# A change to a kernel

A Trainium2 kernel in Tile for eight cores. Each change is traced through the code before it is run; then its result is given, and at the end why.

## The inputs

From the reference program:

~~~python
kernel_name = 'mk_adaln_d1_jaxref_r8_56bee1'
~~~

The reference program's inputs, by name, type and shape, before any split over the cores:

~~~text
L0_attn_x: bfloat16 [1, 2048, 256]
L0_attn_q_w: bfloat16 [256, 256]
L0_attn_k_w: bfloat16 [256, 256]
L0_attn_v_w: bfloat16 [256, 256]
L0_attn_g_w: bfloat16 [256, 256]
L0_attn_out_w: bfloat16 [256, 256]
L0_attn_fc1_w: bfloat16 [256, 1024]
L0_attn_fc1_b: bfloat16 [1024]
L0_attn_fc2_w: bfloat16 [1024, 256]
L0_attn_fc2_b: bfloat16 [256]
L0_attn_retn_norm_w: bfloat16 [256]
L0_attn_final_norm_w: bfloat16 [256]
L0_ffn_gate_w: bfloat16 [16, 256]
L0_ffn_expert_gate_up: bfloat16 [16, 352, 256]
L0_ffn_expert_down: bfloat16 [16, 256, 176]
L0_ffn_shared_gate_up: bfloat16 [1408, 256]
L0_ffn_shared_down: bfloat16 [256, 704]
L0_ffn_shared_gate_vec: bfloat16 [1, 256]
L0_c: bfloat16 [1, 256]
L0_wmod: bfloat16 [256, 1536]
~~~

## The kernel

This version passes the check below.

~~~python
import contextlib
import numpy as np
import ml_dtypes
import concourse.bass as bass
import concourse.tile as tile
from concourse import mybir
AF = mybir.ActivationFunctionType
ALU = mybir.AluOpType
AX = mybir.AxisListType
BF = mybir.dt.bfloat16
F32 = mybir.dt.float32
ALL8 = ("core_a", "core_b", "hbm")
GROUPS = [list(range(8))]
H, DH, T, EPS = 16, 16, 256, 1e-5
def input_shard_spec():
    return {
        "L0_attn_x": (None, ALL8, None),
        "L0_ffn_expert_gate_up": (ALL8, None, None),
        "L0_ffn_expert_down": (ALL8, None, None),
        "L0_ffn_shared_down": (None, ALL8),
    }
def _constants():
    bf = ml_dtypes.bfloat16
    gam = 1.0 - 2.0 ** (-5.0 - np.arange(H, dtype=np.float64))
    angle = 1.0 / 10000.0 ** np.linspace(0.0, 1.0, DH // 2)
    angle = np.concatenate([angle, angle])
    pos = np.arange(2048, dtype=np.float64)
    cos = np.cos(pos[:, None] * angle)
    sin = np.sin(pos[:, None] * angle)
    sgn = np.where(np.arange(DH) < DH // 2, -1.0, 1.0)
    loc = pos % T
    vdec = 0.25 * gam[None, :] ** (-loc[:, None])
    s = (1.0 - gam[None, :] ** (pos[:, None] + 1)) / (1.0 - gam[None, :])
    invf2 = s * gam[None, :] ** (-2.0 * loc[:, None]) / 16.0
    def shard(t):
        return np.ascontiguousarray(t.reshape(8, 2, 128, 32).transpose(0, 2, 1, 3).reshape(8, 128, 64))
    tab = shard(np.concatenate([vdec, invf2], axis=1)).astype(np.float32)
    cs = shard(np.concatenate([cos, sin * sgn], axis=1)).astype(bf).view(np.float32)
    ws = np.zeros((8, 128, 256))
    for r in range(8):
        for rp in range(r):
            for h in range(H):
                for d in range(DH):
                    ws[r, rp * 16 + d, (h // 8) * 128 + (h % 8) * 16 + d] = gam[h] ** (T * (r - rp))
    mine = np.concatenate([tab, cs, np.ascontiguousarray(ws.astype(bf)).view(np.float32)], axis=2)
    ident = np.eye(128)
    causal = (np.arange(128)[None, :] >= np.arange(128)[:, None]).astype(np.float64)
    bd = np.zeros((128, 136))
    for h in range(8):
        bd[h * 16:(h + 1) * 16, h * 17:(h + 1) * 17] = 1.0
    common = np.ascontiguousarray(np.concatenate([ident, causal, bd], axis=1).astype(bf)).view(np.float32)
    qm = np.zeros((128, 2), np.float32)
    par = (np.arange(128) // 16) % 2
    qm[:, 0] = par == 0
    qm[:, 1] = par == 1
    common = np.concatenate([common, qm], axis=1)
    return (np.ascontiguousarray(mine), np.ascontiguousarray(common))
def kernel(tc, ins, outs):
    with tc.manual_schedule():
        _body(tc, ins, outs)
def _body(tc, ins, outs):
    nc = tc.nc
    out = outs[0]
    mine_np, common_np = _constants()
    mine_d = nc.inline_tensor(mine_np, name="c_mine")
    common_d = nc.inline_tensor(common_np, name="c_common")
    def I(n):
        return ins[n]
    def row(n):
        return I(n).rearrange("(a n) -> a n", a=1)
    with tc.sbuf_pool(name="w", bufs=1) as P, tc.sbuf_pool(name="t2", bufs=2) as P2, \
            tc.sbuf_pool(name="t8", bufs=16) as P8, tc.tile_pool(name="dr", bufs=1, space=bass.MemoryType.DRAM) as PD, \
            tc.psum_pool(name="ptp", bufs=2) as PT, tc.psum_pool(name="pmm", bufs=4) as PM, \
            tc.psum_pool(name="pacc", bufs=2) as PA, contextlib.ExitStack() as stack:
        def psT(shape, name, dt=BF):
            return PT.tile(shape, dt, name=name, tag="tp")
        def psM(shape, name):
            return PM.tile(shape, F32, name=name, tag="mm")
        def psA(shape, name):
            return PA.tile(shape, F32, name=name, tag="acc")
        def load(eng, dst, src):
            return eng.dma_start(out=dst, in_=src)
        TT, TS, STT = nc.vector.tensor_tensor, nc.vector.tensor_scalar, nc.vector.scalar_tensor_tensor
        ACT = nc.scalar.activation
        MM = nc.tensor.matmul
        PLT = nc.gpsimd.tensor_tensor
        I32 = mybir.dt.int32
        R2 = range(2)
        def after(b, a):
            tc.add_manual_dep(b.ins, a.ins.name, mybir.DependencyInfo(mybir.DependencyClass.NoSync, mybir.DependencyReason.DATA),
                              reason="order")
        wz = P.tile([128, 512], BF, name="wz")
        nc.vector.memset(wz[:], 0.0)
        ones = P.tile([128, 128], BF, name="ones")
        nc.vector.memset(ones[:], 1.0)
        rows = P.tile([1, 768], BF, name="rows")
        x = P.tile([128, 2, 256], BF, name="x")
        load(nc.sync, x[:], I("L0_attn_x")[0].rearrange("(i p) e -> p i e", p=128))
        load(nc.scalar, rows[:, 0:256], I("L0_c")[:, :])
        load(nc.gpsimd, rows[:, 256:512], row("L0_attn_retn_norm_w"))
        load(nc.gpsimd, rows[:, 512:768], row("L0_attn_final_norm_w"))
        nc.scalar.preload_act_table(AF.Silu)
        wmod = P.tile([128, 2, 1536], BF, name="wmod")
        wm = I("L0_wmod").rearrange("(k p) n -> p k n", p=128)
        load(nc.sync, wmod[:, :, 0:512], wm[:, :, 0:512])
        common = P.tile([128, 198], F32, name="common")
        load(nc.sync, common[:], common_d[:, :])
        cb16 = common[:, 0:196].bitcast(BF)
        ident, causal, bdm = cb16[:, 0:128], cb16[:, 128:256], cb16[:, 256:392]
        qm = common[:, 196:198]
        w4 = P.tile([128, 2, 1024], BF, name="w4")
        for n, nm in enumerate(["q", "k", "v", "g"]):
            load(nc.sync, w4[:, :, n * 256:(n + 1) * 256], I("L0_attn_%s_w" % nm).rearrange("(k p) n -> p k n", p=128))
        pid = nc.sync.partition_id()
        cm = P.tile([128, 224], F32, name="cm")
        load(nc.sync, cm[:], mine_d[bass.ds(pid, 1)].rearrange("a p c -> (a p) c"))
        tab = cm[:, 0:64].rearrange("p (i c) -> p i c", i=2)
        cs = cm[:, 64:96].bitcast(BF).rearrange("p (i c) -> p i c", i=2)
        ws = cm[:, 96:224].bitcast(BF)
        egu = I("L0_ffn_expert_gate_up").rearrange("e (g f) h -> (e g) f h", g=2)
        guA = P.tile([128, 4, 256], BF, name="guA")
        load(nc.sync, guA[:], egu[:, 0:128, :].rearrange("q f h -> f q h"))
        guB = P.tile([96, 2, 256], BF, name="guB")
        for e in R2:
            load(nc.sync, guB[48 * e:48 * e + 48], egu[2 * e:2 * e + 2, 128:176, :].rearrange("g f h -> f g h"))
        shg = P.tile([88, 2, 256], BF, name="shg")
        load(nc.sync, shg[:], I("L0_ffn_shared_gate_up").rearrange("(g f) h -> f g h", g=2)[bass.ds(pid * 88, 88)])
        load(nc.sync, wmod[:, :, 512:1536], wm[:, :, 512:1536])
        wout = P.tile([128, 2, 256], BF, name="wout")
        load(nc.sync, wout[:], I("L0_attn_out_w").rearrange("(k p) n -> p k n", p=128))
        fc1 = P.tile([128, 2, 1024], BF, name="fc1")
        load(nc.sync, fc1[:], I("L0_attn_fc1_w").rearrange("(k p) n -> p k n", p=128))
        fc2 = P.tile([128, 8, 256], BF, name="fc2")
        dn = P.tile([128, 4, 176], BF, name="dn")
        shd = P.tile([128, 2, 88], BF, name="shd")
        b1r = P.tile([128, 1024], BF, name="b1r")
        nc.gpsimd.memset(b1r[:], 0.0)
        b2r = P.tile([1, 256], BF, name="b2r")
        gw = P.tile([17, 256], BF, name="gw")
        def late_loads():
            load(nc.gpsimd, b1r[0:1], row("L0_attn_fc1_b"))
            load(nc.gpsimd, dn[:], I("L0_ffn_expert_down").rearrange("e (b p) i -> p (e b) i", p=128))
            load(nc.gpsimd, shd[:], I("L0_ffn_shared_down").rearrange("(b p) i -> p b i", p=128))
            load(nc.gpsimd, b2r[:], row("L0_attn_fc2_b"))
            load(nc.gpsimd, gw[0:16], I("L0_ffn_gate_w")[:, :])
            load(nc.gpsimd, gw[16:17], I("L0_ffn_shared_gate_vec")[:, :])
        mhalf = P.tile([128, 2], F32, name="mhalf")
        nc.vector.memset(mhalf[:], -0.5)
        tiny = P.tile([128, 1], F32, name="tiny")
        nc.vector.memset(tiny[:], 1e-30)
        h0 = P.tile([128, 2, 257], F32, name="h0")
        nc.vector.memset(h0[:, :, 256:257], float(16.0 * np.sqrt(EPS)))
        x1s = P.tile([128, 2, 257], F32, name="x1s")
        nc.vector.memset(x1s[:, :, 256:257], float(16.0 * np.sqrt(EPS)))
        r8 = P.tile([128, 2, 8], F32, name="r8")
        nc.vector.memset(r8[:], -3.0e38)
        mine2 = P.tile([96, 2, 256], BF, name="mine2")
        nc.vector.memset(mine2[64:96, 1, :], 0.0)
        mine = P.tile([128, 4, 448], BF, name="mine")
        nc.vector.memset(mine[:, :, 440:448], 0.0)
        dummy = psM([128, 512], "dummy")
        for j in range(5):
            MM(dummy[:], lhsT=wz[:, 0:128], rhs=wz[:], start=True, stop=True)
        sall = P.tile([128, 272], BF, name="sall")
        wall = P.tile([128, 8, 4, 448], BF, name="wall")
        dall = P.tile([128, 8, 512], BF, name="dall")
        rall = P.tile([128, 6, 512], BF, name="rall")
        every = [P.tile([128, 8, 256], BF, name="every")]
        ev1 = [P.tile([128, 8, 128], BF, name="ev%d" % i) for i in R2]
        cc = stack.enter_context(tc.collective(
            replica_groups=GROUPS, shared_outs=[sall[:], wall[:], dall[:], rall[:], every[0][:], ev1[0][:], ev1[1][:]], sems=8))
        def transpose2(p, src):
            for k in R2:
                nc.tensor.transpose(p[:, k, :], src[:, k * 128:(k + 1) * 128], ident)
        PC = nc.vector.tensor_copy
        mv = P.tile([128, 2, 2], F32, name="mv1")
        sts = [P2.tile([128, 6], F32, name="l1st") for i in R2]
        for i in R2:
            nc.vector.bn_stats(sts[i][:], x[:, i, :])
        for i in R2:
            nc.vector.bn_aggr(mv[:, i, :], sts[i][:])
        ve = P.tile([128, 2], F32, name="ve1")
        TS(ve[:], mv[:, :, 1], EPS, None, op0=ALU.add)
        rs1 = P.tile([128, 2], F32, name="rs1")
        PLT(rs1[:], ve[:], mhalf[:], op=ALU.pow)
        late_loads()
        pcb = psM([128, 2, 128], "pcb")
        for k in R2:
            MM(pcb[:, k, :], lhsT=rows[:, k * 128:(k + 1) * 128], rhs=ones[0:1], start=(k == 0), stop=(k == 1), skip_group_check=True)
        scb = P.tile([128, 2, 128], BF, name="scb")
        ACT(scb[:], pcb[:], AF.Silu)
        dummy = psM([128, 512], "dummy")
        for j in range(3):
            MM(dummy[:], lhsT=wz[:, 0:128], rhs=wz[:], start=True, stop=True)
        xh = P.tile([128, 2, 256], BF, name="xh")
        for i in R2:
            TS(xh[:, i, :], x[:, i, :], mv[:, i, 0:1], rs1[:, i:i + 1], op0=ALU.subtract, op1=ALU.mult)
        pc = psM([128, 8], "modc")
        for n in range(4):
            for k in R2:
                MM(pc[:, n:n + 1], lhsT=wmod[:, k, n * 128:(n + 1) * 128], rhs=scb[:, k, 0:1],
                   start=(n == 0 and k == 0), stop=False, skip_group_check=True)
        for n in range(4):
            MM(pc[:, 4 + n:5 + n], lhsT=rows[:, 256 + n * 128:384 + n * 128], rhs=ones[0:1, 0:1], start=False, stop=(n == 3),
               skip_group_check=True)
        xts = []
        for i in R2:
            p = psT([128, 2, 128], "xhT")
            transpose2(p, xh[:, i, :])
            xts.append(p)
        pr = psM([128, 512], "modr")
        for k in R2:
            MM(pr[:], lhsT=scb[:, k, :], rhs=wmod[:, k, 0:512], start=(k == 0), stop=(k == 1))
        mc = P.tile([128, 8], F32, name="mc")
        PC(mc[:], pc[:])
        ab = P.tile([128, 4], F32, name="ab")
        STT(ab[:, 0:2], mc[:, 2:4], 1.0, mc[:, 4:6], op0=ALU.add, op1=ALU.mult)
        TT(ab[:, 2:4], mc[:, 0:2], mc[:, 4:6], op=ALU.mult)
        hT = P.tile([128, 2, 2, 128], BF, name="hT")
        qkb = P.tile([128, 2, 32, 2, 8], BF, name="qkb")
        qk = P.tile([128, 2, 512], BF, name="qk")
        vv = P.tile([128, 2, 16, 17], BF, name="vv")
        sg = P.tile([128, 2, 256], BF, name="sg")
        rst = P.tile([128, 2], F32, name="rst")
        rsq = P.tile([128, 2], F32, name="rsq")
        ss1 = P.tile([128, 2], F32, name="ss1")
        invf = P.tile([128, 2, 16], F32, name="invf")
        pqk, pvg = [], []
        for k in R2:
            TS(hT[:, 0, k, :], xts[0][:, k, :], ab[:, k:k + 1], ab[:, 2 + k:3 + k], op0=ALU.mult, op1=ALU.add)
            ACT(hT[:, 1, k, :], xts[1][:, k, :], AF.Identity, bias=ab[:, 2 + k:3 + k], scale=ab[:, k:k + 1])
        for i in R2:
            pq = psA([128, 512], "pqk")
            for k in R2:
                MM(pq[:], lhsT=hT[:, i, k, :], rhs=w4[:, k, 0:512], start=(k == 0), stop=(k == 1))
            pqk.append(pq)
        for i in R2:
            pv = psM([128, 512], "pvg")
            for k in R2:
                MM(pv[:], lhsT=hT[:, i, k, :], rhs=w4[:, k, 512:1024], start=(k == 0), stop=(k == 1))
            pvg.append(pv)
        def mod_s(i):
            STT(h0[:, i, 0:256], pr[:, 256:512], 1.0, xh[:, i, :], op0=ALU.add, op1=ALU.mult)
        def mod_a(i):
            TT(h0[:, i, 0:256], h0[:, i, 0:256], pr[:, 0:256], op=ALU.add)
        def evac_qk(i):
            nc.scalar.copy(qkb[:, i], pqk[i][:].rearrange("p (h j a) -> p h a j", h=32, a=2))
        def rms1(i):
            junk = P2.tile([128, 257], BF, name="junk")
            ACT(junk[:], h0[:, i, :], AF.Square, scale=1.0 / 16.0, accum_out=ss1[:, i:i + 1])
            PLT(rst[:, i:i + 1], ss1[:, i:i + 1], mhalf[:, 0:1], op=ALU.pow)
            nc.gpsimd.tensor_scalar(vv[:, i, :, 16], tab[:, i, 0:16], rst[:, i:i + 1], None, op0=ALU.mult)
        def rotary(i):
            q4 = qkb[:, i]
            m1 = P2.tile([128, 32, 16], BF, name="m1")
            m2 = P2.tile([128, 32, 2, 8], BF, name="m2")
            TT(m1[:], q4.rearrange("p h a j -> p h (a j)"), cs[:, i, 0:16].unsqueeze(1).to_broadcast([128, 32, 16]), op=ALU.mult)
            for par in R2:
                TT(m2[:, :, par, :], q4[:, :, 1 - par, :],
                   cs[:, i, 16 + par * 8:24 + par * 8].unsqueeze(1).to_broadcast([128, 32, 8]), op=ALU.mult)
            yield
            nc.vector.reciprocal(rsq[:, i:i + 1], ss1[:, i:i + 1])
            TT(qk[:, i, :], m1[:].rearrange("p h d -> p (h d)"), m2[:].rearrange("p h a j -> p (h a j)"), op=ALU.add)
            vdr = P2.tile([128, 16], F32, name="vdr")
            TS(vdr[:], tab[:, i, 0:16], rsq[:, i:i + 1], None, op0=ALU.mult)
            yield
            TT(vv[:, i, :, 0:16], pvg[i][:, 0:256].rearrange("p (h d) -> p h d", d=16),
               vdr[:].unsqueeze(2).to_broadcast([128, 16, 16]), op=ALU.mult)
            yield
        def silu_g(i):
            ACT(sg[:, i, :], pvg[i][:, 256:512], AF.Silu, scale=rst[:, i:i + 1])
        def wide(k, g):
            pt = psT([128, 448], "wT")
            for e in R2:
                nc.tensor.transpose(pt[:, e * 128:(e + 1) * 128], guA[:, 2 * e + g, k * 128:(k + 1) * 128], ident)
            nc.tensor.transpose(pt[:, 256:352], guB[:, g, k * 128:(k + 1) * 128], ident[0:96, 0:96])
            nc.tensor.transpose(pt[:, 352:440], shg[:, g, k * 128:(k + 1) * 128], ident[0:88, 0:88])
            return pt
        def wide_out(k, g, pt):
            nc.scalar.copy(mine[:, k * 2 + g, 0:440], pt[:, 0:440])
        evac_qk(0)
        mod_s(0)
        mod_a(0)
        mod_s(1)
        rms1(0)
        evac_qk(1)
        rot = [rotary(0), rotary(1)]
        next(rot[0])
        mod_a(1)
        silu_g(0)
        rms1(1)
        for i in R2:
            nc.gpsimd.tensor_scalar(invf[:, i, :], tab[:, i, 16:32], ss1[:, i:i + 1], None, op0=ALU.mult)
        next(rot[0])
        next(rot[0])
        next(rot[1])
        next(rot[1])
        pS = psA([16, 16, 17], "pS")
        qeos = [P2.tile([128, 2, 2, 128], BF, name="qeo") for i in R2]
        kTs = [P2.tile([128, 2, 128], BF, name="kT") for i in R2]
        As = [P2.tile([128, 4, 2, 2, 128], BF, name="A") for i in R2]
        po = [None, None]
        def state(i):
            for h in range(16):
                MM(pS[:, h, :], lhsT=qk[:, i, 256 + h * 16:272 + h * 16], rhs=vv[:, i, h, :],
                   start=(i == 0 and h == 0), stop=(i == 1 and h == 15), skip_group_check=True)
        def qkT(i):
            pt = psT([128, 4, 128], "qkT")
            for b in range(4):
                nc.tensor.transpose(pt[:, b, :], qk[:, i, b * 128:(b + 1) * 128], ident)
            return pt
        def score_mm(i, pr_):
            psc = psM([128, 2, 2, 128], "psc")
            for hf in R2:
                MM(psc[:, hf], lhsT=kTs[i][32 * pr_:32 * pr_ + 32, hf, :], rhs=qeos[i][32 * pr_:32 * pr_ + 32, hf, :, :],
                   start=(hf == 0), stop=(hf == 1), tile_position=(32 * pr_, 0), skip_group_check=True)
            return psc
        def score(i, pr_, eng):
            mask(i, pr_, eng, score_mm(i, pr_))
        def mask(i, pr_, eng, psc):
            A = As[i]
            if eng == "v":
                TT(A[:, pr_].rearrange("p a b c -> p (a b) c"), psc[:].rearrange("p a b c -> p (a b) c"),
                   causal.unsqueeze(1).to_broadcast([128, 4, 128]), op=ALU.mult)
            else:
                araw = P2.tile([128, 4, 128], BF, name="araw")
                nc.scalar.copy(araw[:], psc[:].rearrange("p a b c -> p (a b) c"))
                nc.gpsimd.affine_select(A[:, pr_].rearrange("p a b c -> p (a b) c"), araw[:], pattern=[[0, 4], [1, 128]],
                                        compare_op=ALU.is_ge, fill=0.0, base=0, channel_multiplier=-1)
        def av(i, pr_):
            if po[i] is None:
                po[i] = psA([128, 16, 17], "po")
            for hf in R2:
                for par in R2:
                    h = hf * 8 + pr_ * 2 + par
                    MM(po[i][:, h, :], lhsT=As[i][:, pr_, hf, par, :], rhs=vv[:, i, h, :], start=(pr_ == 0 and hf == 0 and par == 0),
                       stop=False, skip_group_check=True)
        def carry(i, st, last):
            for hf in R2:
                dst = po[i][:, hf * 8:hf * 8 + 8, :].rearrange("p h c -> p (h c)")
                for par in R2:
                    MM(dst, lhsT=qeos[i][:, hf, par, :], rhs=st[:, hf, :], start=False, stop=last and hf == 1 and par == 1,
                       skip_group_check=True)
        def warm(n, ps=None):
            d = psT([128, 512], "warm", F32) if ps is None else ps([128, 512], "warm")
            for j in range(n):
                MM(d[:], lhsT=wz[:, 0:128], rhs=wz[:], start=True, stop=True)
        TSQ = lambda i, a, pt: TS(qeos[i][:, :, a, :], pt[:, 0:2, :], qm[:, a:a + 1], None, op0=ALU.mult)
        ASQ = lambda i, a, pt: ACT(qeos[i][:, :, a, :], pt[:, 0:2, :], AF.Copy, scale=qm[:, a:a + 1])
        pt = qkT(0)
        nc.scalar.copy(kTs[0][:], pt[:, 2:4, :])
        ASQ(0, 0, pt)
        ASQ(0, 1, pt)
        silu_g(1)
        next(rot[1])
        state(0)
        p00 = score_mm(0, 0)
        p01 = score_mm(0, 1)
        p02 = score_mm(0, 2)
        mask(0, 0, "v", p00)
        mask(0, 1, "a", p01)
        pt = qkT(1)
        state(1)
        nc.scalar.copy(kTs[1][:], pt[:, 2:4, :])
        ASQ(1, 0, pt)
        ASQ(1, 1, pt)
        smine = P.tile([16, 272], BF, name="smine")
        PC(smine[:], pS[:].rearrange("p h c -> p (h c)"))
        nc.vector.memset(fc2[:, 0, 0:1], 0.0)
        inc = cc.remote_dma_broadcast_einops(sall[:], smine[:], remote_sem=cc.sems[0], repeat="R p f -> S (R p) f")
        cc.wait_inc(cc.sems[0], inc, acquire=[sall[:]])
        load(nc.sync, fc2[:], I("L0_attn_fc2_w").rearrange("(k p) n -> p k n", p=128))
        mask(0, 2, "v", p02)
        score(0, 3, "a")
        score(1, 0, "v")
        score(1, 1, "a")
        pc2 = psT([128, 6], "modc2", F32)
        for n, blk in enumerate([6, 7, 8, 9, 10, 11]):
            for k in R2:
                MM(pc2[:, n:n + 1], lhsT=wmod[:, k, blk * 128:(blk + 1) * 128], rhs=scb[:, k, 0:1],
                   start=(n == 0 and k == 0), stop=(n == 5 and k == 1), skip_group_check=True)
        av(0, 0)
        mc2 = P.tile([128, 6], F32, name="mc2")
        PC(mc2[:], pc2[:])
        av(0, 2)
        av(0, 1)
        bd0 = P.tile([128, 2, 136], BF, name="bd0")
        pb = psT([128, 2, 136], "pbd0", F32)
        for hf in R2:
            MM(pb[:, hf, :], lhsT=qk[:, 0, 256 + hf * 128:384 + hf * 128],
               rhs=vv[:, 0, hf * 8:hf * 8 + 8, :].rearrange("p h c -> p (h c)"), start=(hf == 0), stop=(hf == 1), skip_group_check=True)
        TT(bd0[:], pb[:], bdm.unsqueeze(1).to_broadcast([128, 2, 136]), op=ALU.mult)
        score(1, 2, "v")
        score(1, 3, "a")
        av(0, 3)
        bds = P.tile([128, 2, 136], BF, name="bds")
        pb = psT([128, 2, 136], "pbds", F32)
        for hf in R2:
            MM(pb[:, hf, :], lhsT=ws[:, hf * 128:(hf + 1) * 128], rhs=sall[:, hf * 136:(hf + 1) * 136], start=(hf == 0), stop=(hf == 1),
               skip_group_check=True)
        TT(bds[:], pb[:], bdm.unsqueeze(1).to_broadcast([128, 2, 136]), op=ALU.mult)
        w0 = wide(0, 0)
        wide_out(0, 0, w0)
        carry(0, bds, True)
        w1 = wide(0, 1)
        ab2 = P.tile([128, 2], F32, name="ab2")
        TS(ab2[:], mc2[:, 2:4], 1.0, None, op0=ALU.add)
        gbc = P.tile([128, 2], F32, name="gbc")
        sgn = P.tile([128, 2], F32, name="sgn")
        TS(sgn[:], mc2[:, 4:6], 0.0, 2.0, op0=ALU.is_ge, op1=ALU.mult)
        STT(gbc[:], mc2[:, 4:6], -1.0, mc2[:, 4:6], op0=ALU.mult, op1=ALU.max)
        TS(sgn[:], sgn[:], 1.0, None, op0=ALU.subtract)
        STT(gbc[:], gbc[:], 0.25, sgn[:], op0=ALU.max, op1=ALU.mult)
        av(1, 0)
        carry(1, bd0, False)
        av(1, 2)
        av(1, 1)
        av(1, 3)
        carry(1, bds, True)
        pg = psM([128, 256], "modg")
        for k in R2:
            MM(pg[:], lhsT=scb[:, k, :], rhs=wmod[:, k, 512:768], start=(k == 0), stop=(k == 1))
        osg = P.tile([128, 2, 256], BF, name="osg")
        ys = [P2.tile([128, 256], BF, name="y") for i in R2]
        yT = P.tile([128, 2, 2, 128], BF, name="yT")
        def norm(i):
            o3 = osg[:, i, :].rearrange("p (h d) -> p h d", d=16)
            sq = P2.tile([128, 16, 17], F32, name="sq")
            ACT(sq[:], po[i][:], AF.Square, scale=0.25)
            nc.scalar.copy(o3, po[i][:, :, 0:16])
            PLT(osg[:, i, :], osg[:, i, :], sg[:, i, :], op=ALU.mult)
            yield
            a = P2.tile([128, 16], F32, name="na")
            nc.vector.tensor_reduce(a[:], sq[:, :, 0:16], axis=AX.X, op=ALU.add)
            den = P2.tile([128, 16], F32, name="nden")
            TT(den[:], sq[:, :, 16], invf[:, i, :], op=ALU.max)
            yield
            STT(a[:], den[:], 16.0 * EPS, a[:], op0=ALU.mult, op1=ALU.add)
            yield
            y = P2.tile([128, 16], F32, name="ny")
            t = P2.tile([128, 16], F32, name="nt")
            TS(t[:].bitcast(I32), a[:].bitcast(I32), 1, None, op0=ALU.logical_shift_right)
            yield
            TS(y[:].bitcast(I32), t[:].bitcast(I32), -1.0, 1597463007.0, op0=ALU.mult, op1=ALU.add)
            yield
            for s_ in R2:
                TT(t[:], y[:], y[:], op=ALU.mult)
                yield
                STT(t[:], t[:], -0.5, a[:], op0=ALU.mult, op1=ALU.mult)
                yield
                STT(y[:], t[:], 1.5, y[:], op0=ALU.add, op1=ALU.mult)
                yield
            TT(ys[i][:].rearrange("p (h d) -> p h d", d=16), o3, y[:].unsqueeze(2).to_broadcast([128, 16, 16]), op=ALU.mult)
            yield
        def send_wall(k):
            inc = cc.remote_dma_broadcast_einops(wall[:, :, 2 * k:2 * k + 2].rearrange("p r a f -> p r (a f)"),
                                                 mine[:, 2 * k:2 * k + 2].rearrange("p a f -> p (a f)"),
                                                 remote_sem=cc.sems[1 + k], repeat="R p f -> S p R f")
            cc.wait_inc(cc.sems[1 + k], inc, acquire=[wall[:, :, 2 * k:2 * k + 2]])
        pf = [[None, None], [None, None]]
        def bias1(i):
            for hf in R2:
                pf[i][hf] = psM([128, 4, 128], "pf1")
                for f4 in range(4):
                    f = hf * 4 + f4
                    MM(pf[i][hf][:, f4, :], lhsT=b1r[:, f * 128:(f + 1) * 128], rhs=ones[:], start=(f4 == 0), stop=False,
                       skip_group_check=True)
        dns = P.tile([128, 4, 128], BF, name="dns")
        dnr = P.tile([128, 2, 2, 48], BF, name="dnr")
        shs = P.tile([128, 2, 88], BF, name="shs")
        def scale_dn(b):
            d4 = dn[:].rearrange("p (e b) j -> p e b j", e=2)[:, :, b, :]
            nc.gpsimd.tensor_scalar(dns[:].rearrange("p (e b) j -> p e b j", e=2)[:, :, b, :], d4[:, :, 0:128], gbc[:, b:b + 1],
                                    None, op0=ALU.mult)
            yield
            nc.gpsimd.tensor_scalar(dnr[:, b], d4[:, :, 128:176], gbc[:, b:b + 1], None, op0=ALU.mult)
            yield
            nc.gpsimd.tensor_scalar(shs[:, b, :], shd[:, b, :], gbc[:, b:b + 1], None, op0=ALU.mult)
            yield
        sd0, sd1 = scale_dn(0), scale_dn(1)
        n0, n1 = norm(0), norm(1)
        pxs, xn, base = [], [], [None, None]
        rs3 = P.tile([128, 2], F32, name="rs3")
        gar = P.tile([128, 256], F32, name="gar")
        grb = P.tile([128, 256], BF, name="grb")
        b2g = P.tile([1, 256], BF, name="b2g")
        grr = P.tile([128, 4, 12, 128], BF, name="grr")
        dmine = P.tile([128, 512], BF, name="dmine")
        def spill(q):
            nc.gpsimd.tensor_copy(grr[:, q].rearrange("p t (r c) -> p t r c", c=16),
                                  wall[:, :, q, 256:448].rearrange("p r (t c) -> p t r c", c=16))
        def basis(i):
            base[i] = P2.tile([128, 256], F32, name="base")
            PLT(base[i][:], x1s[:, i, 0:256], gar[:], op=ALU.mult)
            PLT(base[i][:], base[i][:], x[:, i, :], op=ALU.add)
        def down_T():
            pt = psT([128, 4, 128], "wT")
            for q in range(4):
                nc.tensor.transpose(pt[:, q, :], dns[:, q, :], ident)
            nc.scalar.copy(dmine[:], pt[:].rearrange("p q c -> p (q c)"))
            pt = psT([96, 2, 2, 128], "wT")
            for b in R2:
                nc.tensor.transpose(pt[:, 0, b, :], dnr[:, b].rearrange("p e j -> p (e j)"), ident)
                nc.tensor.transpose(pt[0:88, 1, b, :], shs[:, b, :], ident)
            nc.scalar.copy(mine2[:, 0, :], pt[:, 0].rearrange("p b c -> p (b c)"))
            nc.scalar.copy(mine2[0:88, 1, :], pt[0:88, 1].rearrange("p b c -> p (b c)"))
        def send_down():
            i1 = cc.remote_dma_broadcast_einops(dall[:], dmine[:], remote_sem=cc.sems[3], repeat="R p f -> S p R f")
            cc.wait_inc(cc.sems[3], i1, acquire=[dall[:]])
            i2 = cc.remote_dma_broadcast_einops(rall[:], mine2[:].rearrange("p a c -> p (a c)"), remote_sem=cc.sems[4],
                                                repeat="R (j p) f -> S (R p) j f", sizes={"p": 16})
            cc.wait_inc(cc.sems[4], i2, acquire=[rall[:]])
        def attn_out(i):
            pt = psT([128, 2, 128], "yT")
            transpose2(pt, ys[i])
            nc.scalar.copy(yT[:, i], pt[:])
            yield
            px = psA([128, 256], "px")
            for k in R2:
                MM(px[:], lhsT=yT[:, i, k, :], rhs=wout[:, k, :], start=(k == 0), stop=(k == 1))
            pxs.append(px)
            yield
        def resid(i):
            TT(x1s[:, i, 0:256], pxs[i][:], h0[:, i, 0:256], op=ALU.add)
            junk = P2.tile([128, 257], BF, name="junk")
            ss = P2.tile([128, 1], F32, name="ss3")
            ACT(junk[:], x1s[:, i, :], AF.Square, scale=1.0 / 16.0, accum_out=ss[:])
            PLT(rs3[:, i:i + 1], ss[:], mhalf[:, 0:1], op=ALU.pow)
        def rms3(i):
            n = P2.tile([128, 256], BF, name="xn")
            TS(n[:], x1s[:, i, 0:256], rs3[:, i:i + 1], None, op0=ALU.mult)
            xn.append(n)
        fc2g = P.tile([128, 8, 256], BF, name="fc2g")
        def fold2(f):
            TT(fc2g[:, f:f + 2, :], fc2[:, f:f + 2, :], grb[:].unsqueeze(1).to_broadcast([128, 2, 256]), op=ALU.mult)
        xnT = P.tile([128, 2, 2, 128], BF, name="xnT")
        def xnTp(i):
            pt = psT([128, 2, 128], "xnT")
            transpose2(pt, xn[i])
            for k in R2:
                TS(xnT[:, i, k, :], pt[:, k, :], mc[:, 6 + k:7 + k], None, op0=ALU.mult)
        ge = P.tile([128, 2, 8, 128], BF, name="ge")
        p2s = []
        def ffn1(i, hfs=R2):
            for hf in hfs:
                for f4 in range(4):
                    f = hf * 4 + f4
                    for k in R2:
                        MM(pf[i][hf][:, f4, :], lhsT=fc1[:, k, f * 128:(f + 1) * 128], rhs=xnT[:, i, k, :],
                           start=False, stop=(f4 == 3 and k == 1), skip_group_check=True)
                ACT(ge[:, i, hf * 4:hf * 4 + 4, :], pf[i][hf][:], AF.Gelu_apprx_tanh)
        def ffn2(i):
            p2 = psA([128, 256], "p2")
            MM(p2[:], lhsT=ones[0:1], rhs=b2g[:], start=True, stop=False)
            for f in range(8):
                MM(p2[:], lhsT=ge[:, i, f, :], rhs=fc2g[:, f, :], start=False, stop=(f == 7))
            p2s.append(p2)
        xo = P.tile([128, 2, 256], F32, name="xo")
        xh2 = P.tile([128, 2, 256], BF, name="xh2")
        h2T = P.tile([128, 2, 2, 128], BF, name="h2T")
        mv2 = P.tile([128, 2, 2], F32, name="mv2")
        rs2 = P.tile([128, 2], F32, name="rs2")
        def ln2(i):
            TT(xo[:, i, :], p2s[i][:], base[i][:], op=ALU.add)
            yield
            st = P2.tile([128, 6], F32, name="l2st")
            nc.vector.bn_stats(st[:], xo[:, i, :])
            yield
            nc.vector.bn_aggr(mv2[:, i, :], st[:])
            yield
            ve2 = P2.tile([128, 1], F32, name="ve2")
            TS(ve2[:], mv2[:, i, 1:2], EPS, None, op0=ALU.add)
            PLT(rs2[:, i:i + 1], ve2[:], mhalf[:, 0:1], op=ALU.pow)
            yield
            TS(xh2[:, i, :], xo[:, i, :], mv2[:, i, 0:1], rs2[:, i:i + 1], op0=ALU.subtract, op1=ALU.mult)
            yield
        def x2T(i):
            pt = psT([128, 2, 128], "x2T")
            transpose2(pt, xh2[:, i, :])
            for k in R2:
                if i == 0:
                    TS(h2T[:, i, k, :], pt[:, k, :], ab2[:, k:k + 1], mc2[:, k:k + 1], op0=ALU.mult, op1=ALU.add)
                else:
                    ACT(h2T[:, i, k, :], pt[:, k, :], AF.Identity, bias=mc2[:, k:k + 1], scale=ab2[:, k:k + 1])
        lgp = [None, None]
        def logits(i):
            lgp[i] = psA([128, 17], "lg")
            for k in R2:
                MM(lgp[i][:], lhsT=h2T[:, i, k, :], rhs=gT[:, k, :], start=(k == 0), stop=(k == 1))
        next(n0)
        wide_out(0, 1, w1)
        send_wall(0)
        nc.scalar.preload_act_table(AF.Gelu_apprx_tanh)
        for _ in n0:
            pass
        next(sd0)
        next(n1)
        next(sd0)
        next(sd0)
        pt = psT([128, 2, 18], "gT")
        for k in R2:
            nc.tensor.transpose(pt[:, k, 0:17], gw[:, k * 128:(k + 1) * 128], ident[0:17, 0:17])
        gT = P.tile([128, 2, 17], BF, name="gT")
        nc.scalar.copy(gT[:], pt[:, :, 0:17])
        gsg = P.tile([128, 256], F32, name="gsg")
        ACT(gsg[:], pg[:], AF.Sign, bias=tiny[:])
        bias1(0)
        w10 = wide(1, 0)
        a0, a1 = attn_out(0), attn_out(1)
        next(a0)
        gab = P.tile([128, 256], F32, name="gab")
        ACT(gab[:], pg[:], AF.Abs)
        wide_out(1, 0, w10)
        next(a0)
        wide_out(1, 1, wide(1, 1))
        send_wall(1)
        bias1(1)
        for _ in range(4):
            next(n1)
        STT(gar[:], gab[:], 0.25, gsg[:], op0=ALU.max, op1=ALU.mult)
        resid(0)
        for _ in range(3):
            next(n1)
        PC(grb[:], gar[:])
        for _ in range(3):
            next(n1)
        warm(3)
        rms3(0)
        xnTp(0)
        warm(1)
        next(n1)
        basis(0)
        for _ in range(3):
            next(sd1)
        ffn1(0, (0,))
        next(a1)
        ffn1(0, (1,))
        next(a1)
        for f in range(0, 8, 2):
            fold2(f)
        TT(b2g[:], b2r[:], gar[0:1, :], op=ALU.mult)
        resid(1)
        rms3(1)
        ffn2(0)
        basis(1)
        xnTp(1)
        ffn1(1)
        l0, l1 = ln2(0), ln2(1)
        for _ in range(4):
            next(l0)
        down_T()
        nc.scalar.preload_act_table(AF.Silu)
        next(l0)
        x2T(0)
        ffn2(1)
        logits(0)
        spill(0)
        send_down()
        fin = P.tile([128, 2, 256], BF, name="fin")
        cwb = P.tile([128, 2, 19, 128], BF, name="cwb")
        cwd = [PD.tile([17, 128], BF, name="cwd%d" % i) for i in R2]
        cwTs = [P2.tile([17, 128], BF, name="cwT") for i in R2]
        groups = [("f", r) for r in range(0, 8, 2)] + [("r", 0), ("r", 3), ("s", 0), ("s", 3)]
        def route(i):
            lgs = P2.tile([128, 17], F32, name="lgs")
            PC(lgs[:], lgp[i][:])
            yield
            t8 = P2.tile([128, 8], F32, name="t8")
            nc.vector.max(t8[:], lgs[:, 0:16])
            zz = P2.tile([128, 17], F32, name="zz")
            PC(zz[:, 16:17], lgs[:, 16:17])
            yield
            TS(zz[:, 0:16], lgs[:, 0:16], t8[:, 0:1], None, op0=ALU.subtract)
            th = P2.tile([128, 17], F32, name="th")
            ACT(th[:], zz[:], AF.Tanh, scale=0.5)
            PC(r8[:, i, 0:4], t8[:, 0:4])
            yield
            mr = P2.tile([128, 16], F32, name="mr")
            nc.vector.match_replace(mr[:], r8[:, i, :], lgs[:, 0:16], 3.0e38)
            yield
            om = P2.tile([128, 16], F32, name="om")
            TS(om[:], th[:, 0:16], -1.0, 1.0, op0=ALU.mult, op1=ALU.add)
            msk = P2.tile([128, 16], F32, name="msk")
            TS(msk[:], mr[:], 2.9e38, None, op0=ALU.is_ge)
            yield
            nc.vector.reciprocal(om[:], om[:])
            cw = P2.tile([128, 17], BF, name="cw")
            TS(cw[:, 16:17], th[:, 16:17], 0.5, 0.5, op0=ALU.mult, op1=ALU.add)
            yield
            STT(om[:], th[:, 0:16], 1.0, om[:], op0=ALU.add, op1=ALU.mult)
            yield
            dl = P2.tile([128, 16], F32, name="dl")
            s4 = P2.tile([128, 1], F32, name="s4")
            nc.vector.tensor_tensor_reduce(dl[:], om[:], msk[:], op0=ALU.mult, op1=ALU.add, scale=1.0, scalar=0.0, accum_out=s4[:])
            yield
            nc.vector.reciprocal(s4[:], s4[:])
            yield
            TS(cw[:, 0:16], dl[:], s4[:], None, op0=ALU.mult)
            yield cw
        def spread_T(i, cw):
            pt = psT([17, 128], "cwT")
            nc.tensor.transpose(pt[:], cw[:], ident)
            return pt
        def spread(i, pt):
            nc.scalar.copy(cwTs[i][:], pt[:])
            eng = nc.sync if i == 0 else nc.gpsimd
            eng.dma_start(out=cwd[i][:, :], in_=cwTs[i][:])
            flat = cwd[i][:, :].rearrange("e t -> (e t)")
            eng.dma_start(out=cwb[:, i, 0:17, :].rearrange("p e t -> p (e t)"), in_=flat.unsqueeze(0).to_broadcast([128, 2176]))
            eng.dma_start(out=cwb[:, i, 17:19, :].rearrange("p e t -> p (e t)"),
                          in_=flat[0:2048].rearrange("(r c) -> r c", r=8).unsqueeze(1).to_broadcast([8, 16, 256]))
        hhs, sus, accs, cnts = {}, {}, {}, [[0, 0], [0, 0]]
        def gate_up(n_):
            i, (kind, a) = n_ // 8, groups[n_ % 8]
            n = 4 if kind == "f" else 3
            pgu = [psM([128, 4, 128], "pg%d" % g) for g in R2]
            for g in R2:
                for t in range(n):
                    for k in R2:
                        if kind == "f":
                            l = wall[:, a + t // 2, k * 2 + g, (t % 2) * 128:(t % 2) * 128 + 128]
                        else:
                            l = grr[:, k * 2 + g, (0 if kind == "r" else 6) + a + t, :]
                        MM(pgu[g][:, t, :], lhsT=l, rhs=h2T[:, i, k, :], start=(t == 0 and k == 0),
                           stop=(t == n - 1 and k == 1), skip_group_check=True)
            yield
            sl = P2.tile([128, 4, 128], BF, name="sl")
            ACT(sl[:, 0:n], pgu[0][:, 0:n], AF.Silu)
            yield
            su = P8.tile([128, 4, 128], BF, name="su")
            TT(su[:, 0:n], sl[:, 0:n], pgu[1][:, 0:n], op=ALU.mult)
            sus[n_] = su
            yield
        def weigh(n_):
            i, (kind, a) = n_ // 8, groups[n_ % 8]
            n = 4 if kind == "f" else 3
            hh = sus[n_]
            if kind == "f":
                c = cwb[:, i, 2 * a:2 * a + 4, :]
            else:
                ci = 16 if kind == "s" else (17 if a == 0 else 18)
                c = cwb[:, i, ci:ci + 1, :].to_broadcast([128, 3, 128])
            TT(hh[:, 0:n], sus[n_][:, 0:n], c, op=ALU.mult)
            hhs[n_] = hh
        def down(n_, cols=(0, 1)):
            i, (kind, a) = n_ // 8, groups[n_ % 8]
            if i not in accs:
                accs[i] = [psA([128, 128], "macc%d" % c) if c == 0 else PT.tile([128, 128], F32, name="macc1", tag="tp") for c in R2]
            n = 4 if kind == "f" else 3
            for c in cols:
                for t in range(n):
                    if kind == "f":
                        o = (t % 2) * 256 + c * 128
                        w = dall[:, a + t // 2, o:o + 128]
                    else:
                        o = (0 if kind == "r" else 256) + c * 128
                        w = rall[:, a + t, o:o + 128]
                    MM(accs[i][c][:], lhsT=hhs[n_][:, t, :], rhs=w, start=(cnts[i][c] == 0), stop=(cnts[i][c] == 27))
                    cnts[i][c] += 1
        def finish(i, cols=(0, 1)):
            z = 0 if len(cols) == 2 else 1
            for c in cols:
                TT(fin[:, i, c * 128:c * 128 + 128], accs[i][c][:], xo[:, i, c * 128:c * 128 + 128], op=ALU.add)
            sl_ = slice(cols[0] * 128, cols[-1] * 128 + 128)
            dst, src = (every[0][:], fin[:, 0, :]) if i == 0 else (ev1[cols[0]][:], fin[:, 1, sl_])
            sem = cc.sems[5 + i + cols[0]]
            inc = cc.remote_dma_broadcast_einops(dst, src, remote_sem=sem, repeat="R p f -> S p R f")
            cc.wait_inc(sem, inc, acquire=[dst])
            nc.sync.dma_start(out=out[0].rearrange("(r i p) h -> i p r h", p=128, i=2)[i][:, :, sl_], in_=dst)
        rt = [route(0), route(1)]
        cws = [None, None]
        def steps(i, n):
            for _ in range(n):
                v = next(rt[i], None)
                cws[i] = v if v is not None else cws[i]
        gu = [gate_up(n_) for n_ in range(16)]
        def go(*a):
            for n_ in a:
                next(gu[n_], None)
        go(0)
        next(l1)
        steps(0, 2)
        next(l1)
        go(0)
        go(1)
        steps(0, 1)
        next(l1)
        next(l1)
        go(0)
        steps(0, 3)
        go(1, 1, 2)
        next(l1)
        steps(0, 4)
        go(2, 2, 3)
        pcw = spread_T(0, cws[0])
        go(3)
        x2T(1)
        spread(0, pcw)
        go(3)
        spill(1)
        spill(2)
        spill(3)
        go(4)
        logits(1)
        go(4, 4)
        steps(1, 3)
        go(5, 5, 5)
        steps(1, 3)
        go(6, 6, 6)
        steps(1, 6)
        go(7, 7, 7)
        go(8)
        pcw = spread_T(1, cws[1])
        spread(1, pcw)
        go(8, 8)
        go(9, 9, 9)
        for k in range(3):
            weigh(k)
        dq = 0
        for n_, c in zip(range(10, 16), (3, 3, 2, 2, 2, 1)):
            go(n_)
            for k in range(c):
                down(dq)
                dq += 1
                if dq == 8:
                    finish(0)
            go(n_, n_)
            nxt = {10: 6, 11: 8, 12: 10, 13: 12, 14: 15, 15: 16}[n_]
            for k in range(dq, nxt):
                if k not in hhs:
                    weigh(k)
        while dq < 13:
            down(dq)
            dq += 1
        for c in R2:
            for k in range(13, 16):
                down(k, (c,))
            finish(1, (c,))
~~~

## The check

Each version is built for the chip and then run in the instruction-level simulator with its race detector on. The run must end, and the outputs must be finite and agree with the reference within bounds. A version can fail by a data race, a semaphore race, a deadlock, NaN or inf, wrong values, a read of memory that it has not written, or a refusal by the build. The simulator fills memory that was never written with NaN and refuses most reads of bytes that still belong to an earlier tile. Tile gives a tile its slot at its first write; tiles of one tag take their slots in the order in which the code first writes them, while other ready work may be reordered; a deadlock over slots is found when the kernel is built.

## Change 1, to the kernel above

~~~diff
--- before.py
+++ after.py
@@ -166,9 +166,9 @@
         dall = P.tile([128, 8, 512], BF, name="dall")
         rall = P.tile([128, 6, 512], BF, name="rall")
         every = [P.tile([128, 8, 256], BF, name="every")]
-        ev1 = [P.tile([128, 8, 128], BF, name="ev%d" % i) for i in R2]
+        ev1 = P.tile([128, 8, 256], BF, name="ev")
         cc = stack.enter_context(tc.collective(
-            replica_groups=GROUPS, shared_outs=[sall[:], wall[:], dall[:], rall[:], every[0][:], ev1[0][:], ev1[1][:]], sems=8))
+            replica_groups=GROUPS, shared_outs=[sall[:], wall[:], dall[:], rall[:], every[0][:], ev1[:]], sems=8))
         def transpose2(p, src):
             for k in R2:
                 nc.tensor.transpose(p[:, k, :], src[:, k * 128:(k + 1) * 128], ident)
@@ -578,10 +578,12 @@
             pt = psT([128, 2, 128], "x2T")
             transpose2(pt, xh2[:, i, :])
             for k in R2:
+                yield
                 if i == 0:
                     TS(h2T[:, i, k, :], pt[:, k, :], ab2[:, k:k + 1], mc2[:, k:k + 1], op0=ALU.mult, op1=ALU.add)
                 else:
                     ACT(h2T[:, i, k, :], pt[:, k, :], AF.Identity, bias=mc2[:, k:k + 1], scale=ab2[:, k:k + 1])
+            yield
         lgp = [None, None]
         def logits(i):
             lgp[i] = psA([128, 17], "lg")
@@ -651,7 +653,8 @@
         down_T()
         nc.scalar.preload_act_table(AF.Silu)
         next(l0)
-        x2T(0)
+        for _ in x2T(0):
+            pass
         ffn2(1)
         logits(0)
         spill(0)
@@ -706,7 +709,9 @@
             eng = nc.sync if i == 0 else nc.gpsimd
             eng.dma_start(out=cwd[i][:, :], in_=cwTs[i][:])
             flat = cwd[i][:, :].rearrange("e t -> (e t)")
-            eng.dma_start(out=cwb[:, i, 0:17, :].rearrange("p e t -> p (e t)"), in_=flat.unsqueeze(0).to_broadcast([128, 2176]))
+            for a, b in ((0, 8), (8, 17)):
+                eng.dma_start(out=cwb[:, i, a:b, :].rearrange("p e t -> p (e t)"),
+                              in_=flat[a * 128:b * 128].unsqueeze(0).to_broadcast([128, (b - a) * 128]))
             eng.dma_start(out=cwb[:, i, 17:19, :].rearrange("p e t -> p (e t)"),
                           in_=flat[0:2048].rearrange("(r c) -> r c", r=8).unsqueeze(1).to_broadcast([8, 16, 256]))
         hhs, sus, accs, cnts = {}, {}, {}, [[0, 0], [0, 0]]
@@ -758,15 +763,15 @@
                     MM(accs[i][c][:], lhsT=hhs[n_][:, t, :], rhs=w, start=(cnts[i][c] == 0), stop=(cnts[i][c] == 27))
                     cnts[i][c] += 1
         def finish(i, cols=(0, 1)):
-            z = 0 if len(cols) == 2 else 1
             for c in cols:
                 TT(fin[:, i, c * 128:c * 128 + 128], accs[i][c][:], xo[:, i, c * 128:c * 128 + 128], op=ALU.add)
             sl_ = slice(cols[0] * 128, cols[-1] * 128 + 128)
-            dst, src = (every[0][:], fin[:, 0, :]) if i == 0 else (ev1[cols[0]][:], fin[:, 1, sl_])
+            dst = (every[0] if i == 0 else ev1)[:, :, sl_]
             sem = cc.sems[5 + i + cols[0]]
-            inc = cc.remote_dma_broadcast_einops(dst, src, remote_sem=sem, repeat="R p f -> S p R f")
+            inc = cc.remote_dma_broadcast_einops(dst, fin[:, i, sl_], remote_sem=sem, repeat="R p f -> S p R f")
             cc.wait_inc(sem, inc, acquire=[dst])
-            nc.sync.dma_start(out=out[0].rearrange("(r i p) h -> i p r h", p=128, i=2)[i][:, :, sl_], in_=dst)
+            if cols[-1] == 1:
+                nc.sync.dma_start(out=out[0].rearrange("(r i p) h -> i p r h", p=128, i=2)[i], in_=(every[0] if i == 0 else ev1)[:])
         rt = [route(0), route(1)]
         cws = [None, None]
         def steps(i, n):
@@ -785,48 +790,62 @@
         go(1)
         steps(0, 1)
         next(l1)
+        go(0)
         next(l1)
-        go(0)
-        steps(0, 3)
-        go(1, 1, 2)
-        next(l1)
-        steps(0, 4)
-        go(2, 2, 3)
-        pcw = spread_T(0, cws[0])
-        go(3)
-        x2T(1)
-        spread(0, pcw)
-        go(3)
         spill(1)
         spill(2)
         spill(3)
+        steps(0, 2)
+        go(1, 1, 2)
+        steps(0, 2)
+        go(2, 2, 3)
+        steps(0, 2)
+        go(3)
+        next(l1)
+        steps(0, 1)
+        go(3)
         go(4)
+        pcw = spread_T(0, cws[0])
+        xt1 = x2T(1)
+        next(xt1)
+        go(4)
+        spread(0, pcw)
+        next(xt1)
+        go(4)
+        go(5, 5)
+        next(xt1)
+        go(5)
+        go(6, 6, 6)
         logits(1)
-        go(4, 4)
-        steps(1, 3)
-        go(5, 5, 5)
-        steps(1, 3)
-        go(6, 6, 6)
-        steps(1, 6)
-        go(7, 7, 7)
+        go(7, 7)
+        steps(1, 2)
+        go(7)
+        steps(1, 1)
+        go(8, 8)
+        steps(1, 2)
         go(8)
+        steps(1, 2)
+        go(9, 9)
+        steps(1, 1)
+        go(9)
+        steps(1, 2)
+        go(10)
         pcw = spread_T(1, cws[1])
+        go(10)
         spread(1, pcw)
-        go(8, 8)
-        go(9, 9, 9)
+        go(10)
+        go(11, 11, 11)
         for k in range(3):
             weigh(k)
         dq = 0
-        for n_, c in zip(range(10, 16), (3, 3, 2, 2, 2, 1)):
-            go(n_)
+        for n_, c in zip(range(12, 16), (3, 3, 2, 3)):
             for k in range(c):
                 down(dq)
                 dq += 1
                 if dq == 8:
                     finish(0)
-            go(n_, n_)
-            nxt = {10: 6, 11: 8, 12: 10, 13: 12, 14: 15, 15: 16}[n_]
-            for k in range(dq, nxt):
+            go(n_, n_, n_)
+            for k in range(dq, {12: 6, 13: 8, 14: 11, 15: 16}[n_]):
                 if k not in hhs:
                     weigh(k)
         while dq < 13:
~~~

### Trace

1. Hunks in order.
- `ev1` goes from two `[128, 8, 128]` tiles to one `[128, 8, 256]` tile "ev". `shared_outs` lists it once.
- `x2T` becomes a generator with a `yield` before each k and one at the end. Touches tag "tp" and `h2T`.
- `x2T(0)` is drained by a `for` loop.
- `spread` splits the 17-row broadcast into rows 0:8 and 8:17 of `cwb`.
- `finish` sends to column slices of `every[0]`/`ev1`, and stores only if `cols[-1] == 1`. Sems 5, 6, 7.
- The tail schedule is rewritten: `go`, `steps`, `l1`, `spill`, `xt1`, `logits(1)`, `weigh`/`down`. Tags "mm", "tp", "acc", `su`, `sl`.

2. `ev1` space. Old: 2 × 8 × 128 × 2 = 4096 bytes per partition. New: 8 × 256 × 2 = 4096. No growth. No remaining line uses `ev1[0]` or `ev1[1]` as a list; `finish` writes `(every[0] if i == 0 else ev1)[:, :, sl_]`, a tile in both arms.

3. Is the strided remote destination legal? `ev1[:, :, 0:128]` is [128, 8, 128] with r step 256 and runs of 128. `fin[:, 1, 0:128]` is [128, 128], matching "R p f -> S p R f". `send_wall` already writes `wall[:, :, 2 * k:2 * k + 2]`, r step 1792 and runs of 896, under one `wall[:]` entry in `shared_outs`. So a slice of a registered tile with a gap between r rows is a form this kernel already uses with the same pattern string.

4. Are the sends and the store ordered? `finish(0)`: cols (0, 1), sl_ 0:256, sem 5+0+0 = 5, store, since `cols[-1]` is 1. `finish(1, (0,))`: sl_ 0:128, sem 6, no store. `finish(1, (1,))`: sl_ 128:256, sem 7, then the store of `ev1[:]`. The store spans bytes acquired by two waits: sem 6 with `acquire=[dst]` for columns 0:128 and sem 7 for 128:256. Both `wait_inc` calls precede the store in code, and the tracker orders the read after each access to overlapping bytes. The union of the two acquires is the whole tile. Each sem has one send and one wait, so no wait can be met by other increments.

5. Could a peer overwrite what is being read? A peer's sem 7 write lands in columns 128:256; the only local reader is the final store, behind sem 7. A peer's sem 6 write lands in 0:128, also read only there. Locally, the TT into `fin[:, 1, 128:256]` runs while the first send may read `fin[:, 1, 0:128]`: disjoint bytes. The store shape is out[i] = [128, 8, 256] against [128, 8, 256]; i = 0 and i = 1 cover the output once each. Even if sends and waits sat on one queue, every core sends 5 before it waits for 5, likewise 6 and 7, so there is no cycle across cores.

6. `spread`: rows 0:8 take `flat[0:1024]` to [128, 1024]; rows 8:17 take `flat[1024:2176]`, 9 × 128 = 1152. Together 2176, as before. Rows 17:19 unchanged. The Trainium skill says that a DMA reading what an earlier DMA wrote is not ordered by the queue and needs the completion semaphore; `cwd[i]` is a tile of pool `dr`, so both reads are tracked against the write `eng.dma_start(out=cwd[i][:, :]...)`. The sources repeat, the destinations do not.

7. `x2T` trips. First `next`: `pt`, both transposes for k = 0 and 1, stop. Second: k = 0 scaling. Third: k = 1 scaling, final `yield`. For i = 0 the loop runs all of it before `logits(0)`. For i = 1 there are three `next(xt1)`, all before `logits(1)` and before `go(8, 8)`, the first reader of `h2T[:, 1]`. Its input `xh2[:, 1]` is the fifth `next(l1)`: one after the second group's `go(0)`, one after `steps(0, 2)`, two around the later `go(0)`, one after `go(3)`: five, before `xt1 = x2T(1)`. That closes.

8. `route` needs ten steps to yield `cw`. For i = 0: 2+1+2+2+2+1 = 10, before `spread_T(0, cws[0])`. For i = 1: 2+1+2+2+1+2 = 10, before `spread_T(1, cws[1])`, and after `logits(1)` sets `lgp[1]`. A shortfall would have passed None to `cw[:]`; there is none.

9. `go` counts, three each. gu0: three single calls. gu1: `go(1)` plus two of `go(1, 1, 2)`. gu2: one there plus two of `go(2, 2, 3)`. gu3: one there plus two `go(3)`. gu4: three `go(4)`. gu5: `go(5, 5)`, `go(5)`. gu6: one call of three. gu7, gu8, gu9: two plus one. gu10: three singles. gu11 to gu15: three at once.

10. Slots of "mm", four, two per unit: unit n needs unit n−2 finished. gu2 starts after gu0's third step; gu3 starts after gu1's; gu4 starts after `go(2, 2, 3)`; gu5 at `go(5, 5)` after gu3's last `go(3)`; gu6 after gu4's third, which stands before `go(5, 5)`; gu7 after `go(5)`; gu8 after gu6; gu10 after `go(8)`; gu11 after gu9. `sl` with two slots follows the same spacing. `su` has 16 slots for 16 units.

11. Slots of "tp", two: wT, wT, x2T0, cwT0, x2T1, cwT1, macc1(0), macc1(1). In the new code `spread_T(0)` still precedes `x2T(1)`. x2T1 reuses x2T0, read long before; cwT1 reuses cwT0, read by the copy in `spread(0)`; macc1(0) reuses x2T1, read by the third `next(xt1)`; macc1(1) reuses cwT1, read in `spread(1)`. "acc": lg1 takes p2(1), read by the first `next(l1)`; macc0(0) takes lg0 and macc0(1) takes lg1, each read by its route's first step. Every release stands earlier in code than the new first write, so no cycle appears.

12. `spill(1..3)` now come before `go(4)`. They read `wall` after both `send_wall` waits. gu4 (kind "r") reads all four `grr` q, written by spills 0 to 3. gpsimd has the l1 pow ahead of them, so the fifth l1 step is not trapped behind them.

13. Last loop. weigh 0–2. n_=12: down 0–2, weigh 3–5. n_=13: down 3–5, weigh 6–7. n_=14: down 6, 7, dq = 8, `finish(0)`, weigh 8–10. n_=15: down 8–10, weigh 11–15 after `go(15, 15, 15)`. Then down 11, 12, and 13–15 per column. Each `down` has its `hhs`; each `weigh` its `sus`; `cwb` halves are written by `spread(0)` and `spread(1)` before. Each accumulator sees 4·4 + 4·3 = 28 matmuls, matching `== 27` for the stop.

14. Weighing: no slot, count, shape or semaphore disagrees. The riskiest new access is the store of `ev1[:]` across two acquired halves; it closes at `if cols[-1] == 1:`, which puts it after both `cc.wait_inc(sem, inc, acquire=[dst])`. The forecast is a pass.

Verdict before the run: it passes the check (chance of passing: 89 in 100).

### Result

The version passed the check.

## Why change 1 passed

A near version read memory that it had not written, or went out of bounds:

~~~text
concourse.bass_interp.WorkerFailure: Worker process crashed during simulation: 1 (exit code 1), 2 (exit code 1), 3 (exit code 1), 4 (exit code 1), 5 (exit code 1), 7 (exit code 1), 8 (exit code 1)
Worker 1 raised RuntimeError: Attempt to read data for sbuf tensor grr_512 (id: 92) accessed memory that's uninitialized
(The other workers' errors are in this exception's `raised`, and on stderr.)
~~~

From that version to this one:

~~~diff
--- before.py
+++ after.py
@@ -793,4 +793,7 @@
         go(0)
         next(l1)
+        spill(1)
+        spill(2)
+        spill(3)
         steps(0, 2)
         go(1, 1, 2)
@@ -809,7 +812,4 @@
         spread(0, pcw)
         next(xt1)
-        spill(1)
-        spill(2)
-        spill(3)
         go(4)
         go(5, 5)
~~~

The easiest place to break was the moved first read of `grr`. `groups[4]` is `("r", 0)`. Before its first `yield`, `gate_up(4)` therefore issues every matmul with `l = grr[:, k * 2 + g, ...]`, where k and g each take 0 and 1. That covers q = 0, 1, 2 and 3.

`spill(0)` stands before `send_down()`. The printed lines `spill(1)`, `spill(2)` and `spill(3)` stand after the fourth `next(l1)`, ahead of the first `go(4)`, so all four q are written first.

The near version had those three lines after the second `next(xt1)`. By then two of the three `go(4)` calls had been traced, and the first had already read q 1 to 3 with only q 0 written. Its message names `grr_512` as uninitialized. It does not name the q; likely q 2, the k = 1 operand of the first group.

The deciding rule comes from the check: a version can fail by a read of memory that it has not written, as these matmuls' read of `grr` did in the near version. Tile orders a read after the writes that stand before it in the code, and it does not move a later writer ahead of it.

The rest also holds: the store of `ev1[:]` follows both waits, and both routes take ten steps.

On a chip. No chip run of this version is shown, and a pass in the simulator leaves that open.

The trace in hindsight. The forecast was right. Step 12 decided it: it has `spill(1..3)` before `go(4)` and gu4 reading all four q. Step 14 named the `ev1[:]` store as riskiest instead, but the near run broke at `grr`.

Step 7 is false in two phrases. "`go(8, 8)`, the first reader of `h2T[:, 1]`" is wrong: `logits(1)` stands earlier and reads `h2T[:, 1]`, still after the third `next(xt1)`. "one after the second group's `go(0)`" is wrong: the first `next(l1)` follows the first `go(0)`; the total of five holds.

The pass settles, in the simulator, the strided broadcast into `ev1` and the store across two acquires.

To carry over. When a schedule of generators is reordered, find the first step that reads each staged buffer, list every index it reads before its first yield, and check that all the writes of those indices stand earlier in the code.
